# A change to a kernel

A Trainium2 kernel in raw Bass. Each change is traced through the code before it is run; then its result is given, and at the end why.

## The inputs

From the reference program:

~~~python
kernel_name = 'mk_metaformer_d2_conv_nhwc1024_r4_0cff22'
~~~

The reference program's inputs, by name, type and shape:

~~~text
x: float32 [4, 24, 16, 256]
L0_conv_W_qkv: float32 [256, 768]
L0_conv_W_proj: float32 [256, 256]
L0_conv_b_proj: float32 [256]
L0_ffn_gate_w: float32 [256, 8]
L0_ffn_gate_b: float32 [8]
L0_ffn_w1: float32 [8, 256, 1024]
L0_ffn_b1: float32 [8, 1024]
L0_ffn_w2: float32 [8, 1024, 256]
L0_ffn_b2: float32 [8, 256]
L1_conv_W_qkv: float32 [256, 768]
L1_conv_W_proj: float32 [256, 256]
L1_conv_b_proj: float32 [256]
L1_ffn_router_w: float32 [256, 8]
L1_ffn_W1: float32 [8, 256, 1344]
L1_ffn_b1: float32 [8, 1344]
L1_ffn_W2: float32 [8, 672, 256]
L1_ffn_b2: float32 [8, 256]
~~~

## The kernel

This version passes the check below. Parts that the changes do not touch are left out, as marked.

~~~python
from contextlib import ExitStack
import concourse.bass as bass
from concourse import mybir
F32 = mybir.dt.float32
F32R = mybir.dt.float32r
BF16 = mybir.dt.bfloat16
F16 = mybir.dt.float16
I32 = mybir.dt.int32
ALU = mybir.AluOpType
ACT = mybir.ActivationFunctionType
AX = mybir.AxisListType
P = 128
B, N, PIX, C = 4, 24, 16, 256
BN = B * N
TOKENS = B * N * PIX
TILES = TOKENS // P
KC = C // P
HEADS, HD = 16, 16
HPH = P // HD
GROUP = 4
HGROUPS = HEADS // GROUP
NPT = P // PIX
E, TOPK = 8, 2
PAIRS = TILES * TOPK
ACT_TILES = 8
MAX_BLOCKS = (TOKENS * TOPK + E * (P - 1)) // P
MIN_BLOCKS = TOKENS * TOPK // P
TABLE = MAX_BLOCKS + 3
TAB = MAX_BLOCKS + MAX_BLOCKS % 2
ROW_CHUNKS = 4
BUSY_LOAD, BUSY_TOP, BUSY_LIST, BUSY_GATHER, BUSY_LAST, BUSY_CHUNK = 18, 28, 16, 12, 4, 5
XT_BANKS = (2, 3, 7, 0, 1, 4)
# ... lines 33 to 38 stand in the diff
FOLD_MM, FOLD = 3, 7
PIECES = 4
NEG = -1.0e30
BIG_ROW = 4096
GROUPS = PAIRS // 2
TO_BLOCK = 1.5 * 2.0 ** 30
class Ffn:
    def __init__(self, wide, full, tail, first_tiles, chunk):
        self.wide, self.full, self.tail, self.chunk, self.chunks = wide, full, tail, chunk, wide // chunk
        self.kt = full + int(tail > 0)
        self.hidden = full * P + tail
        self.tiles = (slice(0, first_tiles), slice(first_tiles, self.kt))
        self.seed_wide = wide + (0 if tail else C)
FFN = [Ffn(wide=1024, full=8, tail=0, first_tiles=4, chunk=512), Ffn(wide=1344, full=5, tail=32, first_tiles=2, chunk=336)]
STACK_LOW, STACK_BIAS_LOW, STACK_ROWS = 64, 96, 98
WORDS = [KC * f.wide + f.kt * C for f in FFN]
SLOT_WORDS = max(WORDS)
SEED_WIDE = max(f.seed_wide for f in FFN)
LN_EPS = (1e-6, 1e-5)
class LayerSems:
    def __init__(self, sem, L):
        self.conv_in = sem(f"conv_in_{L}")
        self.route_in = sem(f"route_in_{L}")
        self.var = sem(f"var_{L}")
        self.std = sem(f"std_{L}")
        self.rstd = sem(f"rstd_{L}")
        self.xn = sem(f"xn_{L}")
        self.xn_dve = sem(f"xn_dve_{L}")
        self.xnT_mm = sem(f"xnT_mm_{L}")
        self.xnT = sem(f"xnT_{L}")
        self.xm = sem(f"xm_{L}")
        self.qk_mm = sem(f"qk_mm_{L}")
        self.k_sb = sem(f"k_sb_{L}")
        self.qm = sem(f"qm_{L}")
        self.s_mm = sem(f"s_mm_{L}")
        self.sub = sem(f"sub_{L}")
        self.expd = sem(f"expd_{L}")
        self.attn = sem(f"attn_{L}")
        self.v_mm = sem(f"v_mm_{L}")
        self.v = sem(f"v_{L}")
        self.aT_mm = sem(f"aT_mm_{L}")
        self.aT = sem(f"aT_{L}")
        self.av_mm = sem(f"av_mm_{L}")
        self.o_act = sem(f"o_act_{L}")
        self.o_dve = sem(f"o_dve_{L}")
        self.oT_mm = sem(f"oT_mm_{L}")
        self.y_mm = sem(f"y_mm_{L}")
        self.b_added = sem(f"b_added_{L}")
        self.xn2 = sem(f"xn2_{L}")
        self.lg = sem(f"lg_{L}")
        self.top2 = sem(f"top2_{L}")
        self.exp8 = sem(f"exp8_{L}")
        self.cnt_mm = sem(f"cnt_mm_{L}")
        self.gates = sem(f"gates_{L}")
        self.hot_rows = sem(f"hot_rows_{L}")
        self.hot_blk = sem(f"hot_blk_{L}")
        self.tab_mm = sem(f"tab_mm_{L}")
# ... lines 96 to 101 left out
        self.gcol = sem(f"gcol_{L}")
        self.scol = sem(f"scol_{L}")
        self.xT_mm = sem(f"xT_mm_{L}")
# ... lines 105 to 125 left out
def metaformer(nc, x, conv_w, ffn_w, out):
    with ExitStack() as ctx:
        def sb(name, shape, dt=F32):
            return ctx.enter_context(nc.sbuf_tensor(name, shape, dt))
# ... lines 130 to 155 left out
        expert_io = sb("expert_io", [P, KC * TOKENS - PAIRS * P // 2])
# ... lines 157 to 163 left out
        broute = sb("broute", [P, E])
        xn = region_a[:, 0:TILES * C].rearrange("p (i c) -> p i c", i=TILES)
        probs = region_a[0:BN, 0:HEADS * BN].rearrange("p (h m) -> p h m", h=HEADS)
        qmask = region_a[:, 1536:1536 + HEADS * BN].rearrange("p (h n) -> p h n", h=HEADS)
        o_sb = region_a[0:BN, :].rearrange("p (q c) -> p q c", q=PIX)
        xnT = region_b[:, :].rearrange("p (k t) -> p k t", k=KC)
        outT = region_b[:, :].rearrange("p (k n q) -> p k n q", k=KC, q=PIX)
        v_sb = raw[0:BN, 1, 0:PIX * (C + E)].rearrange("p (q c) -> p q c", q=PIX)
        attnT = region_d[0:BN, 0:HEADS * BN].rearrange("p (h n) -> p h n", h=HEADS)
        kT = region_d[:, HEADS * BN:(HEADS + KC) * BN].rearrange("p (k n) -> p k n", k=KC)
        xm = sb("xm", [P, TILES, KC, NPT])
        less_max = sb("less_max", [BN, HEADS])
        row_sum = sb("row_sum", [BN, HEADS])
        stats = sb("stats", [P, TILES, 6])
        mean_var = sb("mean_var", [P, TILES, 2])
        table_out = sb("table_out", [P, 5])
        std = sb("std", [P, TILES])
        eps_col = sb("eps_col", [P, 2])
        rstd = sb("rstd", [P, TILES])
        less_mean = sb("less_mean", [P, TILES])
        xn2 = raw[:, 1, 0:TILES * C].rearrange("p (i c) -> p i c", i=TILES)
        logits = sb("logits", [P, TILES, E])
        all_ones = sb("all_ones", [P, P])
        b_col = sb("b_col", [P, KC])
        b_route = sb("b_route", [P, KC, E])
        b_logit = sb("b_logit", [P, E])
        wprojT = sb("wprojT", [P, KC, C])
        v_logits = sb("v_logits", [BN, PIX, E])
        lg2 = sb("lg2", [P, TILES, E])
        prob8 = sb("prob8", [P, TILES, E])
        past_io = expert_io[:, 2 * C + FFN[1].chunk * 2:]
        cand = past_io[:, 0:TILES * E].rearrange("p (i e) -> p i e", i=TILES)
        m_top = sb("m_top", [P, TOPK, TILES])
        pick = sb("pick", [P, TOPK, TILES, E], BF16)
        nth = sb("nth", [P, TILES, E])
        gate = sb("gate", [P, TOPK, TILES])
        gate_part = sb("gate_part", [P, 3, TOPK, TILES], BF16)
        small = sb("small", [P, 4, TILES])
        incl = sb("incl", [P, E, TILES])
        place = sb("place", [P, E, TILES])
        slot_of = sb("slot_of", [P, TILES, E])
        term = past_io[:, TILES * E:3 * TILES * E].rearrange("p (k i e) -> p k i e", k=TOPK, e=E)
        padded = sb("padded", [P, E])
        slots_of = sb("slots_of", [P, 1 + E])
        first_slot = sb("first_slot", [P, 1 + E])
        endblk = sb("endblk", [P, E])
        slot_f = sb("slot_f", [P, PAIRS])
        blk_slot = sb("blk_slot", [P, PAIRS])
        less_blk = sb("less_blk", [P, PAIRS], BF16)
        less_row = sb("less_row", [P, PAIRS], BF16)
        blk_cmp = sb("blk_cmp", [1, TABLE, E])
        blk_e = sb("blk_e", [1, 4, TABLE])
        tab_e = sb("tab_e", [1, TABLE], I32)
        tab_pieces = sb("tab_pieces", [1, TABLE], I32)
        tab_blocks = sb("tab_blocks", [1, 1], I32)
        id_sb = sb("id_sb", [P, 2, TAB])
# ... lines 220 to 226 stand in the diff
        last_y = [raw[:, 1, (2 * TILES + 2 * n) * P:][:, 0:C] for n in range(2)]
        last_rel = sb("last_rel", [P, 2, TILES])
        gcol = sb("gcol", [P, 1], I32)
        scol = sb("scol", [P, 4], I32)
        ident = sb("ident", [P, P])
        q_mask = sb("q_mask", [P, HPH])
        in_batch = sb("in_batch", [B, BN], BF16)
        other_batch = sb("other_batch", [B, GROUP, BN], BF16)
        after_or_at = sb("after_or_at", [P, P], BF16)
        ones = sb("ones", [P, P], BF16)
        iota_i = sb("iota_i", [P, P], I32)
        iota = sb("iota", [P, P])
        token_i = sb("token_i", [P, TILES], I32)
        token_id = sb("token_id", [P, TOPK, TILES], F16)
        tile_first = sb("tile_first", [P, TILES])
        less_iota = sb("less_iota", [P, P, 2], BF16)
        scan_keep = sb("scan_keep", [P, E, TILES])
        tie_keep = sb("tie_keep", [P, TILES, E])
        busy_in = sb("busy_in", [P, P], BF16)
        token_blk = onehot_blk[:, :, 0, :, :].bitcast(F16)
        xn_dram = nc.dram_tensor("xn_dram", [TOKENS, C], F32).ap()
        x_logits_dram = nc.dram_tensor("x_logits_dram", [BN * PIX, E], F32).ap()
        mid_dram = nc.dram_tensor("mid_dram", [TOKENS, C], F32).ap()
        x_rows = x.rearrange("b n p c -> (b n p) c")
        out_rows = out.rearrange("b n p c -> (b n p) c")
        lay = [LayerSems(sem, L) for L in range(2)]
        made_seq = sem("made_seq")
        const_done = sem("const_done")
        busy_ready = sem("busy_ready")
        fold_mm = sem("fold_mm")
        fold = sem("fold")
        scores_dma = sem("scores_dma")
        rows_mm = sem("rows_mm")
        rows_added = sem("rows_added")
        x_in = [sem(f"x_in{i}") for i in range(4)]
        x_part = sem("x_part")
        last_hot = sem("last_hot")
        stat = sem("stat")
        dve_chain = sem("dve_chain")
        rows_go = sem("rows_go")
        swept = sem("swept")
        seed_dma = sem("seed_dma")
        seed_in = sem("seed_in")
        part_in = [sem(f"part_in{i}") for i in range(PIECES)]
        raw_dma = [sem(f"raw_dma{i}") for i in range(2)]
        block = ctx.enter_context(nc.Block(no_gpsimd_drain=True))
        def pair_of(xT, j):
            return xT[:, :, 2 * j * P:2 * (j + 1) * P].rearrange("p k (i t) -> p i k t", i=2)
        def wait_xn(eng, s, tiles):
            eng.wait_ge(s.xn, min(tiles, ACT_TILES))
            if tiles > ACT_TILES:
                eng.wait_ge(s.xn_dve, tiles - ACT_TILES)
        def register(b):
            return not isinstance(b, int)
        def after(b, n):
            return register(b) or b >= n
        def y_half(half):
            return y_rows[:, half * C:(half + 1) * C]
# ... lines 285 to 292 left out
        def block_count(eng):
            return eng.value_load(tab_blocks[0:1, 0:1], min_val=0, max_val=MAX_BLOCKS - MIN_BLOCKS) + MIN_BLOCKS
        def steps(eng, begin, end_less, blocks, step):
            with eng.Fori(begin, MIN_BLOCKS - end_less) as b:
                step(b)
            with eng.Fori(MIN_BLOCKS - end_less, MAX_BLOCKS - end_less) as b:
                with eng.If(b + end_less < blocks):
                    step(b)
                with eng.Else():
                    eng.nop()
        def block_loop(eng, step, lead, tab=None, gates=None):
            blocks = block_count(eng)
            step(0)
            if gates is not None:
                gates()
            step(1)
            if tab is not None:
                eng.wait_ge(tab, 3)
            steps(eng, 2, lead, blocks, step)
            for n in range(lead, 0, -1):
                step(blocks - n, ahead=False, left=n)
            step(blocks, ahead=False, last=True)
        def piece_range(eng, b):
            if not after(b, 2):
# ... lines 317 to 320 left out
        def for_pieces(eng, pieces, split):
# ... lines 322 to 324 left out
            def piece(i):
                with eng.If(first + i < end):
# ... lines 327 to 332 left out
        def expert_views(w, L, slot):
            f = FFN[L]
            w1 = w[:, slot, 0:KC * f.wide].rearrange("p (k n) -> p k n", k=KC)
            w2 = w[:, slot, KC * f.wide:KC * f.wide + f.kt * C].rearrange("p (k n) -> p k n", k=f.kt)
            return w1, w2
        def seed_row(L, slot):
            wide = FFN[L].seed_wide
            return seed_rows[:, 0:SEED_ROWS * wide].rearrange("p (s n) -> p s n", s=SEED_ROWS)[:, slot, :]
        def piece_parts(L, q, low):
# ... lines 342 to 344 left out
            if tail_words:
                n = C // PIECES
                rows = slice(STACK_LOW, STACK_BIAS_LOW + 1) if low else slice(0, STACK_ROWS)
                parts.append((rows, bass.ds((q % PIECES) * n + PIECES * w, n)))
            return parts
        @block.sync
        def _(sp):
# ... lines 352 to 377 left out
            def load_expert(L, e, half):
                f = FFN[L]
                w1, w2 = expert_views(raw, L, half)
# ... lines 381 to 391 left out
                for part, (to, src, end) in enumerate(parts):
# ... lines 393 to 399 left out
                    done = part_in[part] if e < SLOTS else raw_dma[half]
# ... lines 401 to 404 left out
                    if e >= SLOTS:
                        loads[half] += 1 + len(stacked) * (part == PIECES - 1)
                    if e >= SLOTS + 2 and pieces == -(-f.wide // (WORDS[L] // PIECES)):
                        seed_loaded()
            def expert_loaded(L, half):
                sp.wait_ge(raw_dma[half], 16 * loads[half])
# ... lines 411 to 416 left out
            for L in range(2):
# ... lines 418 to 423 left out
                xn_v = xn_dram.rearrange("(i p) c -> p i c", p=P)
# ... lines 425 to 451 left out
                if L == 0:
# ... lines 453 to 455 left out
                    blocks = block_count(sp)
                    sp.wait_ge(s.gated, blocks)
                    sp.wait_ge(s.added, 16 * (blocks - 2))
# ... lines 459 to 464 left out
        def _(pool):
# ... lines 466 to 475 left out
                                    pattern=[[-HD, HPH]], channel_multiplier=1))
            made(pool.affine_select(out=q_mask[:, :], in_=q_mask[:, :], compare_op=ALU.is_ge, fill=0.0, base=HD - 1,
                                    pattern=[[HD, HPH]], channel_multiplier=-1))
            made(pool.memset(in_batch[:, :], 1.0))
            made(pool.affine_select(out=in_batch[:, :], in_=in_batch[:, :], compare_op=ALU.is_ge, fill=0.0,
                                    base=0, pattern=[[1, BN]], channel_multiplier=-N))
            made(pool.affine_select(out=in_batch[:, :], in_=in_batch[:, :], compare_op=ALU.is_ge, fill=0.0,
                                    base=N - 1, pattern=[[-1, BN]], channel_multiplier=N))
            made(pool.memset(other_batch[:, :, :], 0.0))
            made(pool.affine_select(out=other_batch[:, :, :], in_=other_batch[:, :, :], compare_op=ALU.is_ge, fill=NEG,
                                    base=0, pattern=[[0, GROUP], [1, BN]], channel_multiplier=-N))
            made(pool.affine_select(out=other_batch[:, :, :], in_=other_batch[:, :, :], compare_op=ALU.is_ge, fill=NEG,
                                    base=N - 1, pattern=[[0, GROUP], [-1, BN]], channel_multiplier=N))
            pool.sem_inc(const_done, 1)
            made(pool.memset(after_or_at[:, :], -1.0))
            made(pool.affine_select(out=after_or_at[:, :], in_=after_or_at[:, :], compare_op=ALU.is_ge, fill=0.0,
                                    base=0, pattern=[[-1, P]], channel_multiplier=1))
            made(pool.memset(ones[:, :], 1.0))
            made(pool.iota(iota_i[:, :], pattern=[[1, P]], base=0, channel_multiplier=0))
            made(pool.tensor_copy(iota[:, :], iota_i[:, :]))
            made(pool.iota(token_i[:, :], pattern=[[P, TILES]], base=0, channel_multiplier=0))
            made(pool.tensor_copy(tile_first[:, :], token_i[:, :]))
            made(pool.iota(token_i[:, :], pattern=[[P, TILES]], base=1, channel_multiplier=1))
            for k in range(TOPK):
                made(pool.tensor_copy(token_id[:, k, :], token_i[:, :]))
            for r in range(2):
                made(pool.tensor_scalar(less_iota[:, :, r], iota[:, :], -1.0, None, ALU.mult))
            if SLOT_WORDS > WORDS[0]:
                made(pool.memset(raw[:, :, WORDS[0]:SLOT_WORDS], 0.0))
            made(pool.memset(gather_tab[:, TAB:TABLE], 0))
            made(pool.memset(one_rows[:, :], 1.0))
            made(pool.memset(scan_keep[:, :, :], 1.0))
            made(pool.memset(scan_keep[:, :, 0:1], 0.0))
            made(pool.memset(tie_keep[:, :, :], 1.0))
            made(pool.memset(tie_keep[:, :, 0:1], 0.0))
            made(pool.memset(slots_of[:, 0:1], 0.0))
            pool.sem_inc(const_done, 1)
            for L in range(2):
                s = lay[L]
                w = WORDS[L] // PIECES
                for q in range(PIECES * SLOTS):
                    e, at = q // PIECES, slice((q % PIECES) * w, (q % PIECES + 1) * w)
                    pool.wait_ge(s.first_hi, q + 1)
                    if q == HELD_SPLIT:
                        pool.wait_ge(x_part, L + 1)
                    if L == 1 and q == 0:
                        pool.wait_ge(last_hot, 4)
                        pool.wait_ge(lay[0].moe_done, 1)
                    if FFN[L].tail and q % PIECES == PIECES - 1:
                        at = slice(at.start, WORDS[L] - C)
                        stack = (slice(STACK_LOW, STACK_BIAS_LOW + 1), slice(WORDS[L] - C, WORDS[L]))
                        pool.wait_ge(s.pool_split, q)
                        made(pool.tensor_tensor(w_hi[stack[0], e, stack[1]], raw[stack[0], 0, stack[1]],
                                                w_hi[stack[0], e, stack[1]].bitcast(F32), ALU.subtract))
                    pool.tensor_tensor(w_lo[:, e, at], raw[:, 0, at], w_hi[:, e, at].bitcast(F32), ALU.subtract
                                       ).then_inc(s.pool_split, 1)
                pool.wait_ge(s.pool_split, PIECES * SLOTS)
# ... lines 533 to 547 stand in the diff
                    pool.tensor_copy(scol[:, n:n + 1], col(scatter_tab, b)).then_inc(s.scol, 1)
                    pool.wait_ge(s.scol, b + 1)
                    pool.wait_ge(s.e_sb, b + 1)
                    if after(b, 1):
                        pool.wait_ge(s.added, 16 * b)
                    pool.sem_inc(rows_go, 1)
                    pool.indirect_dma_start(out=acc, out_offset=bass.IndirectOffsetOnAxis(ap=scol[:, n:n + 1], axis=0),
                                            in_=rows, in_offset=None, bounds_check=TOKENS - 1,
# ... lines 556 to 578 stand in the diff
                    with pool.Else():
                        pool.nop()
                if L == 1:
                    for n in range(2):
                        scatter(blocks - 2 + n, last_y[n], 2 + n)
        @block.scalar
        def _(act):
            def high_pieces(L, p, end):
                s, f = lay[L], FFN[L]
                w = WORDS[L] // PIECES
                for q in range(p, end):
                    at = slice((q % PIECES) * w, (q % PIECES + 1) * w)
                    there = (5 if f.tail and q % PIECES == PIECES - 1 else 1) * (q // PIECES + 1)
                    act.wait_ge(part_in[q % PIECES], 16 * (SLOTS * L + there))
                    nc.scalar.copy(w_hi[:, q // PIECES, at], raw[:, 0, at]).then_inc(s.first_hi, 1)
            for L in range(2):
                s, f = lay[L], FFN[L]
                def first_high(p, end):
                    high_pieces(L, p, end)
                def deviations(g, second):
                    act.wait_ge(s.var, TILES * second + 4 * (g + 1))
                    nc.scalar.activation(std[:, 4 * g:4 * g + 4], mean_var[:, 4 * g:4 * g + 4, 1], ACT.Sqrt,
                                         bias=eps_col[:, second:second + 1]).then_inc(s.std, 1)
                def normalise(tiles):
                    act.wait_ge(s.rstd, tiles.start // 4 + 1)
                    for i in tiles:
                        nc.scalar.activation(xn[:, i, :], xres[:, i, :], ACT.Identity,
                                             bias=less_mean[:, i:i + 1], scale=rstd[:, i:i + 1]).then_inc(s.xn, 1)
                def transposed(j):
                    act.wait_ge(s.xnT_mm, j + 1)
                    nc.scalar.copy(pair_of(xnT, j),
                                   bank[XT_BANKS[j]][:, :].rearrange("p (i k t) -> p i k t", i=2, k=KC)
                                   ).then_inc(s.xnT, 1)
                deviations(0, 0)
                normalise(range(0, 4))
                if L == 0:
                    transposed(0)
                deviations(1, 0)
                if L == 1:
                    transposed(0)
                transposed(1)
                ahead = 6 - L
                normalise(range(4, ahead))
                deviations(2, 0)
                normalise(range(ahead, 8))
                for j in range(2, 6):
                    transposed(j)
                def values_out(j):
                    if L == 1 and j == 0:
                        act.wait_ge(lay[0].rows_out, 48)
                    for q in (2 * j, 2 * j + 1):
                        act.wait_ge(s.v_mm, q + 1)
                        nc.scalar.copy(v_sb[:, q, :], bank[V_BANKS[q % 3]][0:BN, 0:C + E]).then_inc(s.v, 1)
                def exponentials(g):
                    act.wait_ge(s.sub, g + 1)
                    for h in range(GROUP * g, GROUP * (g + 1)):
                        o = (h - GROUP * g) * BN
# ... lines 636 to 707 left out
                def xT_high(b):
                    act.wait_ge(s.xT_mm, b + 1)
                    if after(b, 1):
# ... lines 711 to 715 left out
                def seed(b, e, pair):
                    chunks = slice(2 * pair, 2 * pair + 2)
                    act.wait_ge(seed_in, e + (E * L + 1))
                    if after(b, 1):
# ... lines 720 to 722 left out
                def split(q, b):
                    act.wait_ge(s.e_mm, b - 1)
                    act.wait_ge(s.raw_ready, q // PIECES + 1)
                    for rows, at in piece_parts(L, q, 0):
                        copy = nc.scalar.copy(w_hi[rows, (q // PIECES) % SLOTS, at], raw[rows, (q // PIECES) % 2, at])
                    copy.then_inc(s.w_hi, 1)
                def step(b, ahead=True, last=False, left=0):
                    if after(b, 1):
                        for j in range(2):
                            act.wait_ge(s.hT_mm, 2 * b - 1 + j)
                            if f.tail and not register(b) and b == 1 and j == 1:
                                act.wait_ge(s.bias_hot, 1)
                            if after(b, 2):
                                act.wait_ge(s.e_mm, b - 1)
                            part = f.tiles[j]
                            nc.scalar.copy(hT_hi[:, part, :], bank[4 + j][:, 0:(part.stop - part.start) * P]
                                           .rearrange("p (k s) -> p k s", s=P)
                                           ).then_inc(s.hT_hi, 1)
                    if last:
                        return
                    for j in range(2):
                        if L == 0 and j == 1 and ahead:
                            e_next = expert_of(b + 1)
                            pieces = piece_range(act, b)
                        act.wait_ge(s.h_mm, f.chunks * b + j + 1)
                        if L == 0:
                            if after(b, 1):
                                act.wait_ge(s.hT_mm, 2 * b)
                            nc.scalar.activation(h_sb[:, f.chunk * j:f.chunk * (j + 1)], bank[j][:, 0:f.chunk],
                                                 ACT.Silu).then_inc(s.h, 1)
                        else:
                            if after(b, 1):
                                act.wait_ge(s.h, 2 * b)
                            nc.scalar.activation(silu_g[:, f.chunk * j:f.chunk * (j + 1)], bank[2 + j][:, 0:f.chunk],
                                                 ACT.Silu).then_inc(s.silu, 1)
                            if ahead and j == 0:
                                e_next = expert_of(b + 1)
                    if not ahead:
                        return
                    if L == 1:
                        seed(b + 1, e_next, 1)
                        pieces = piece_range(act, b)
                    xT_high(b + 1)
                    seed(b + 1, e_next, 0)
                    if after(b, 2):
                        for_pieces(act, pieces, lambda q: split(q, b))
# ... lines 769 to 773 left out
                block_loop(act, step, 1, s.tab)
                if L == 0:
# ... lines 776 to 782 left out
                    nc.scalar.copy(wprojT[:, :, :], bank[5][:, :].rearrange("p (k c) -> p k c", k=KC)).then_inc(fold, 1)
        @block.vector
        def _(dve):
# ... lines 786 to 790 left out
            for L in range(2):
# ... lines 792 to 897 left out
                for g in range(HGROUPS + 1):
                    if g < HGROUPS:
                        sm_front(g)
                    if L == 0 and g == HGROUPS - 1:
                        dve.wait_ge(fold_mm, 2)
                        nc.vector.tensor_copy(wprojT[:, :, :], bank[5][:, :].rearrange("p (k c) -> p k c", k=KC)
# ... lines 904 to 1030 left out
                nc.vector.tensor_scalar(gather_tab[:, 0:TAB], bank[5][:, 0:TAB], -1.0, 0.0, ALU.add, ALU.max
# ... lines 1032 to 1039 left out
                nc.vector.tensor_scalar(tab_blocks[:, :], endblk[0:1, E - 1:E], -float(MIN_BLOCKS), None, ALU.add
# ... lines 1041 to 1059 left out
                def split(q):
                    dve.wait_ge(s.w_hi, q + 1)
                    slot = (q // PIECES) % SLOTS
                    for n, (rows, at) in enumerate(piece_parts(L, q, 1)):
                        low = (w_lo, w_hi)[n][rows, slot, at]
                        less = nc.vector.tensor_tensor(low, raw[rows, (q // PIECES) % 2, at],
                                                       w_hi[rows, slot, at].bitcast(F32), ALU.subtract)
                    less.then_inc(s.w_lo, 1)
                def gate_bias(b):
                    e = dve.value_load(col(tab_e, b), min_val=0, max_val=E - 1)
                    dve.wait_ge(seed_in, e + (E * L + 1))
                    if after(b, 1):
# ... lines 1072 to 1106 left out
                def tables(b, ahead, last):
                    pieces = piece_range(dve, b) if ahead else None
                    if L == 0 and after(b, 1) and not last:
                        gate_bias(b - 1)
                    return pieces
                def step(b, ahead=True, last=False, left=0):
                    if after(b, 1):
                        for j in range(2):
                            dve.wait_ge(s.hT_hi, 2 * b - 1 + j)
                            part = f.tiles[j]
                            if f.tail and j == 1:
                                rows = slice(f.tail, 2 * f.tail)
                                nc.vector.tensor_tensor(hT_hi[rows, f.full, :], bank[5][rows, 3 * P:4 * P],
                                                        hT_hi[rows, f.full, :].bitcast(F32), ALU.subtract)
# ... lines 1121 to 1127 left out
                    if L == 1 and not last:
                        for j in range(2):
# ... lines 1130 to 1141 left out
                            if ahead and after(b, 2):
# ... lines 1143 to 1147 left out
                    if after(b, 1):
                        dve.wait_ge(s.e_mm, b)
                        if last or left == 1:
                            rows = last_y[int(last)]
                        else:
                            rows = y_sb(b - 1)
                            if after(b, 3):
                                dve.wait_ge(s.added, 16 * (b - 2))
                        if f.tail:
                            nc.vector.tensor_scalar(rows, bank[6][:, 0:C], col(gate_tab, b - 1), None,
                                                    ALU.mult).then_inc(s.e_sb, 1)
                        else:
                            nc.vector.scalar_tensor_tensor(out=rows, in0=bank[6][:, 0:C],
# ... lines 1161 to 1164 left out
                    if ahead and after(b, 2):
                        for_pieces(dve, pieces, split)
                block_loop(dve, step, 1, gates=gates)
        @block.tensor
        def _(pe):
# ... lines 1170 to 1188 left out
            def fold_router(of):
                pe.wait_ge(fold, FOLD * of + 4)
                for k in range(KC):
                    for kd in range(KC):
                        pe.matmul(bank[5][:, k * E:(k + 1) * E], wprojT[:, kd, k * P:(k + 1) * P],
# ... lines 1194 to 1202 left out
            for L in range(2):
# ... lines 1204 to 1278 left out
                    if j >= 4:
                        pe.wait_ge((s.o_act, s.o_dve)[j % 2], (j - 4) // 2 + 1)
                    for h in (2 * j, 2 * j + 1):
                        o = (h - 2 * j) * C
                        mm = pe.matmul(bank[j % 4][0:BN, o:o + C], attnT[:, h, :], v_sb[:, :, h * HD:(h + 1) * HD],
                                       start=True, stop=True)
                    mm.then_inc(s.av_mm, 1)
                for j in range(8):
                    k, q0 = j // 4, 4 * (j % 4)
                    if j % 4 == 0:
                        pe.wait_ge(s.o_act, 2 * (k + 1))
                        pe.wait_ge(s.o_dve, 2 * (k + 1))
                    if j >= 4:
                        pe.wait_ge((s.o_act, s.o_dve)[j % 2], 4 + (j - 4) // 2 + 1)
                    for q in range(4):
                        mm = pe.transpose(bank[4 + j % 4][:, q * BN:(q + 1) * BN], o_sb[:, q0 + q, k * P:(k + 1) * P],
                                          ident[0:BN, 0:BN])
                    mm.then_inc(s.oT_mm, 1)
                def project(j, i, k):
                    n = NPT * (2 * j + i)
                    return pe.matmul(bank[2 * (j % 4) + i][:, 0:C + E], outT[:, k, n:n + NPT, :], wproj[:, k, :],
                                     start=(k == 0), stop=(k == KC - 1))
                pe.wait_ge(s.o_act, 6)
                pe.wait_ge(s.o_dve, 6)
                pe.wait_ge(fold, FOLD * L + 6)
                for i in range(2):
                    project(0, i, 0)
                pe.wait_ge(s.o_act, 8)
                pe.wait_ge(s.o_dve, 8)
                for j in range(6):
                    if j >= 4:
                        pe.wait_ge(s.attn, HGROUPS + j - 3)
                    for i in range(2):
                        for k in range(int(j == 0), KC):
                            mm = project(j, i, k)
                    mm.then_inc(s.y_mm, 1)
                pe.wait_ge(s.attn, HGROUPS + 4)
                keep_busy(BUSY_TOP, 7)
                pe.wait_ge(s.top2, 1)
                if L == 0:
                    pe.wait_ge(const_done, 2)
                for n, m in ((0, after_or_at), (1, ones)):
                    for k in range(TOPK):
                        mm = pe.matmul(bank[4][:, n * E * TILES:(n + 1) * E * TILES], m[:, :],
                                       pick[:, k, :, :].rearrange("p i e -> p e i"), start=(k == 0), stop=(k == TOPK - 1))
                    mm.then_inc(s.cnt_mm, 1)
                keep_busy(BUSY_LIST, 0)
                pe.wait_ge(s.hot_blk, 1)
                for j in range(PAIRS):
                    if j % (PAIRS // ROW_CHUNKS) == 0:
                        pe.wait_ge(s.hot_rows, j // (PAIRS // ROW_CHUNKS) + 1)
                    mm = pe.matmul(bank[5][:, 0:TAB], of_pair(onehot_row, j), of_pair(token_blk, j),
                                   start=(j == 0), stop=(j == PAIRS - 1))
                mm.then_inc(s.tab_mm, 1)
                for n in range(4):
                    pe.matmul(bank[n][:, :], busy_in[:, :],
                              busy_in[:, :].unsqueeze(1).to_broadcast([P, 512 // P, P]), start=True, stop=True
# ... lines 1336 to 1343 stand in the diff
                    else:
                        pe.wait_ge(s.gathered_first, 16)
                    for k in range(KC):
                        mm = pe.transpose(bank[7][:, k * P:(k + 1) * P], rows[:, k * P:(k + 1) * P], ident[:, :])
                    mm.then_inc(s.xT_mm, 1)
                order = (0, 1) if L == 0 else (2, 3, 0, 1)
                def expert_of(b):
                    return pe.value_load(col(tab_e, b), min_val=0, max_val=E - 1)
                def first_product(b, e):
                    pe.wait_ge(s.xT_lo, b + 1)
                    pe.wait_ge(s.w_lo, e * PIECES + PIECES)
                    high, _ = expert_views(w_hi, L, e % SLOTS)
                    low, _ = expert_views(w_lo, L, e % SLOTS)
                    for n, c in enumerate(order):
                        if n % 2 == 0:
                            pe.wait_ge(s.seeded, (L + 1) * b + 1 + n // 2)
                        cs = slice(c * f.chunk, (c + 1) * f.chunk)
                        for k in range(KC):
                            mm = product(bank[c][:, 0:f.chunk], xT_hi[:, k, :], xT_lo[:, k, :], high[:, k, cs],
                                         low[:, k, cs], False, k == KC - 1, onto=True)
                        mm.then_inc(s.h_mm, 1)
                def h_transpose(b):
                    for j in range(2):
                        pe.wait_ge(s.h, 2 * b + 1 + j)
                        if after(b, 1):
                            pe.wait_ge(s.hT_lo, 2 * b - 1 + j)
                        for k in range(f.tiles[j].start, f.tiles[j].stop):
                            rows, o = P, (k - f.tiles[j].start) * P
                            tile = h_sb[:, k * P:(k + 1) * P]
                            if k == f.full:
                                rows = STACK_BIAS_LOW
                                tile = h_sb[:, k * P:k * P + rows]
                            mm = pe.transpose(bank[4 + j][0:rows, o:o + P], tile, ident[:, :])
                        mm.then_inc(s.hT_mm, 1)
                def second_product(b, e):
                    _, high = expert_views(w_hi, L, e % SLOTS)
                    _, low = expert_views(w_lo, L, e % SLOTS)
                    if after(b, 1):
                        pe.wait_ge(s.e_sb, b)
                    for k in range(f.full):
                        for j in range(2):
                            if k == f.tiles[j].start:
                                pe.wait_ge(s.hT_hi, 2 * b + 1 + j)
                        pe.matmul(bank[6][:, 0:C], hT_hi[:, k, :], high[:, k, :], start=(k == 0), stop=False)
                        pe.matmul(bank[6][:, 0:C], hT_hi[:, k, :], low[:, k, :], start=False, stop=False)
                    for k in range(f.full):
                        for j in range(2):
                            if k == f.tiles[j].start:
                                pe.wait_ge(s.hT_lo, 2 * b + 1 + j)
                        mm = pe.matmul(bank[6][:, 0:C], hT_lo[:, k, :], high[:, k, :], start=False, stop=(k == f.kt - 1))
                    if f.tail:
# ... lines 1395 to 1405 stand in the diff
                    first_product(b + 1, e_new)
                blocks = block_count(pe)
                e_old, e_last = expert_of(blocks - 2), expert_of(blocks - 1)
                x_transpose(0, 0)
                first_product(0, expert_of(0))
                pe.wait_ge(s.hot_blk, 4)
                for j in range(PAIRS):
                    mm = pe.matmul(bank[6][:, 0:3 * TAB], of_pair(onehot_row, j), onehot_blk[:, j // 2, 1:4, :, j % 2],
                                   start=(j == 0), stop=(j == PAIRS - 1))
# ... lines 1415 to 1428 stand in the diff
                    for i in range(2):
                        mm = pe.matmul(bank[XT_BANKS[j]][:, i * C:(i + 1) * C], last_hots[n][:, 2 * j + i, :], last_y[n],
                                       start=(n == 0 and i == 0), stop=(n == 1 and i == 1))
                    return mm
                second_product(blocks - 2, e_old)
                h_transpose(blocks - 1)
                if L == 0:
                    pe.wait_ge(last_hot, 2)
                    pe.wait_ge(s.e_sb, blocks - 1)
                    for j in range(EARLY_PAIRS[0]):
                        last_rows(j, 0)
                else:
                    keep_busy(BUSY_LAST, 3)
                second_product(blocks - 1, e_last)
                if L == 0:
                    for j in range(*EARLY_PAIRS):
                        last_rows(j, 0)
                    column_sums(lay[1].route_in, 32)
                    pe.wait_ge(last_hot, 4)
                    pe.wait_ge(s.e_sb, blocks)
                    for j in range(6):
                        if j >= EARLY_PAIRS[1]:
                            last_rows(j, 0)
                        last_rows(j, 1).then_inc(rows_mm, 1)
                        if j == FOLD_PAIR:
                            pe.wait_ge(lay[1].conv_in, 48)
                            pe.wait_ge(fold, FOLD + 1)
                            wproj_transpose()
                    fold_router(1)
_INS = ['x', 'L0_conv_W_qkv', 'L0_conv_W_proj', 'L0_conv_b_proj', 'L0_ffn_gate_w', 'L0_ffn_gate_b', 'L0_ffn_w1',
        'L0_ffn_b1', 'L0_ffn_w2', 'L0_ffn_b2', 'L1_conv_W_qkv', 'L1_conv_W_proj', 'L1_conv_b_proj',
        'L1_ffn_router_w', 'L1_ffn_W1', 'L1_ffn_b1', 'L1_ffn_W2', 'L1_ffn_b2']
def kernel(**inputs):
    import numpy as _np
    import concourse.bacc as _bacc
    from concourse import mybir as _mybir
    from concourse.bass_utils import run_bass_kernel_spmd as _run
    nc = _bacc.Bacc("TRN2", target_bir_lowering=False, num_devices=1)
    arrays, d = {}, {}
    for name in _INS:
        a = _np.ascontiguousarray(inputs[name])
        arrays[f"in_{name}_dram"] = a
        d[name] = nc.dram_tensor(f"in_{name}_dram", a.shape, _mybir.dt.from_np(a.dtype), kind="ExternalInput").ap()
    out = nc.dram_tensor("out_0_dram", (B, N, PIX, C), _mybir.dt.float32, kind="ExternalOutput").ap()
    conv_w = [(d[f'L{n}_conv_W_qkv'], d[f'L{n}_conv_W_proj'], d[f'L{n}_conv_b_proj']) for n in range(2)]
    ffn_w = [(d['L0_ffn_gate_w'], d['L0_ffn_gate_b'], d['L0_ffn_w1'], d['L0_ffn_b1'], d['L0_ffn_w2'], d['L0_ffn_b2']),
             (d['L1_ffn_router_w'], None, d['L1_ffn_W1'], d['L1_ffn_b1'], d['L1_ffn_W2'], d['L1_ffn_b2'])]
    metaformer(nc, d['x'], conv_w, ffn_w, out)
    r = _run(nc, [arrays], core_ids=[0])
    return r.results[0]["out_0_dram"]
~~~

## The check

Each version is built for the chip and then run in the instruction-level simulator with its race detector on. The run must end, and the outputs must be finite and agree with the reference within bounds. A version can fail by a data race, a semaphore race, a deadlock, NaN or inf, wrong values, a read of memory that it has not written, or a refusal by the build. The simulator fills memory that was never written with NaN and refuses most reads of bytes that still belong to an earlier tile.

## Change 1, to the kernel above

~~~diff
--- before.py
+++ after.py
@@ -33,6 +33,7 @@
 EARLY_PAIRS = (1, 2)
 FOLD_PAIR = 1
 HELD_SPLIT = 10
+AHEAD = 3
 SLOTS = 3
 SEED_ROWS = 4
 V_BANKS = (6, 7, 4)
@@ -220,7 +221,7 @@
         gather_tab = sb("gather_tab", [P, TABLE], I32)
         scatter_tab = sb("scatter_tab", [P, TABLE], I32)
         gate_tab = sb("gate_tab", [P, TABLE])
-        xg = expert_io[:, 0:2 * C]
+        xg = [expert_io[:, n * C:(n + 1) * C] for n in range(2)] + [wprojT[:, n, :] for n in range(KC)]
         y_rows = region_b[:, KC * TOKENS - PAIRS * P // 2:KC * TOKENS - PAIRS * P // 2 + 2 * C]
         silu_g = expert_io[:, 2 * C:2 * C + FFN[1].chunk * 2]
         last_hots = [raw[:, 1, n * TILES * P:(n + 1) * TILES * P].rearrange("p (i t) -> p i t", i=TILES) for n in range(2)]
@@ -533,15 +534,17 @@
                 acc = (mid_dram, out_rows)[L]
                 pool.wait_ge(s.rows_out, 3 * 16)
                 pool.wait_ge(s.tab, 1)
-                def gather(b, half):
+                def gather(b, slot):
+                    if after(b, 4):
+                        pool.wait_ge(s.xT_mm, b - 3)
                     if after(b, 2):
-                        pool.wait_ge(s.xT_mm, b - 1)
                         pool.wait_ge(s.gathered, 16 * (b - 1))
+                    if after(b, AHEAD):
                         pool.tensor_copy(gcol[:, :], col(gather_tab, b)).then_inc(s.gcol, 1)
-                        pool.wait_ge(s.gcol, b - 1)
+                        pool.wait_ge(s.gcol, b - (AHEAD - 1))
                         pool.sem_inc(rows_go, 1)
-                    rows = gcol[:, :] if after(b, 2) else gather_tab[:, b:b + 1]
-                    pool.indirect_dma_start(out=xg[:, half * C:(half + 1) * C], out_offset=None, in_=xn_dram,
+                    rows = gcol[:, :] if after(b, AHEAD) else gather_tab[:, b:b + 1]
+                    pool.indirect_dma_start(out=xg[slot], out_offset=None, in_=xn_dram,
                                             in_offset=bass.IndirectOffsetOnAxis(ap=rows, axis=0)
                                             ).then_inc(s.gathered if after(b, 1) else s.gathered_first, 16)
                 def scatter(b, rows, n):
@@ -556,23 +559,26 @@
                                             oob_is_err=False, compute_op=ALU.add).then_inc(s.added, 16)
                 gather(0, 0)
                 gather(1, 1)
+                gather(2, 2)
                 pool.wait_ge(s.store, 3 * 16)
-                def step(b, half=0):
-                    gather(b + 2, half)
+                def step(b, n):
+                    gather(b + AHEAD, (n + AHEAD) % 4)
                     if after(b, 1):
-                        scatter(b - 1, y_half(1 - half), 1 - half)
+                        scatter(b - 1, y_half((n - 1) % 2), (n - 1) % 2)
                 pool.wait_ge(s.tab, 2)
                 blocks = block_count(pool)
-                step(0)
+                step(0, 0)
                 pool.wait_ge(s.tab, 3)
                 step(1, 1)
-                with pool.Fori(2, MIN_BLOCKS - 2, 2) as b:
-                    step(b)
-                    step(b + 1, 1)
-                for n in range(MIN_BLOCKS - 2, MAX_BLOCKS - 1):
+                with pool.Fori(2, MIN_BLOCKS - 6, 4) as b:
+                    for n in range(4):
+                        step(b + n, 2 + n)
+                for n in range(MIN_BLOCKS - 6, MIN_BLOCKS - AHEAD):
+                    step(n, n)
+                for n in range(MIN_BLOCKS - AHEAD, MAX_BLOCKS - 1):
                     with pool.If(blocks > n + 1):
-                        with pool.If(blocks > n + 2):
-                            gather(n + 2, n % 2)
+                        with pool.If(blocks > n + AHEAD):
+                            gather(n + AHEAD, (n + AHEAD) % 4)
                         with pool.Else():
                             pool.nop()
                         scatter(n - 1, y_half((n - 1) % 2), (n - 1) % 2)
@@ -1336,8 +1342,8 @@
                               ).then_inc(swept, 1)
                 keep_busy(BUSY_GATHER, 7)
                 pe.wait_ge(s.tab, 2)
-                def x_transpose(b, half):
-                    rows = xg[:, half * C:(half + 1) * C]
+                def x_transpose(b, slot):
+                    rows = xg[slot]
                     if after(b, 1):
                         pe.wait_ge(s.gathered, 16 * b)
                         pe.wait_ge(s.xT_lo, b)
@@ -1395,11 +1401,11 @@
                         mm = pe.matmul(bank[6][:, 0:C], hT_hi[0:STACK_ROWS, f.full, :], high[0:STACK_ROWS, f.full, :],
                                        start=False, stop=True)
                     mm.then_inc(s.e_mm, 1)
-                def step(b, half):
+                def step(b, slot):
                     if after(b, 1):
                         e_old = expert_of(b - 1)
                     e_new = expert_of(b + 1)
-                    x_transpose(b + 1, half)
+                    x_transpose(b + 1, slot)
                     if after(b, 1):
                         second_product(b - 1, e_old)
                     h_transpose(b)
@@ -1415,14 +1421,14 @@
                 mm.then_inc(s.tab_mm, 1)
                 step(0, 1)
                 pe.wait_ge(s.tab, 3)
-                step(1, 0)
-                with pe.Fori(2, MIN_BLOCKS - 2, 2) as b:
-                    step(b, 1)
-                    step(b + 1, 0)
-                with pe.Fori(MIN_BLOCKS - 2, MAX_BLOCKS, 2) as b:
-                    for n in range(2):
+                step(1, 2)
+                with pe.Fori(2, MIN_BLOCKS - 2, 4) as b:
+                    for n in range(4):
+                        step(b + n, (3 + n) % 4)
+                with pe.Fori(MIN_BLOCKS - 2, MAX_BLOCKS - 2, 4) as b:
+                    for n in range(4):
                         with pe.If(b + n + 1 < blocks):
-                            step(b + n, 1 - n)
+                            step(b + n, (3 + n) % 4)
                         with pe.Else():
                             pe.nop()
                 def last_rows(j, n):
~~~

### Trace

1. The diff, in order.
   - It adds `AHEAD = 3`.
   - `xg` becomes a list of four [128, 256] fp32 slots: two in `expert_io`, and two that are `wprojT[:, 0, :]` and `wprojT[:, 1, :]`.
   - `gather` takes a slot. Its waits on `xT_mm` and `gcol` change, and `rows_go` and `gcol` now start at block 3.
   - `gather(2, 2)` is added before the `store` wait, and `step` gathers `b + AHEAD`.
   - The Pool loops become a Fori by 4, three plain steps and a conditional tail.
   - `x_transpose` and the PE `step` take a slot, and both PE loops go by 4.

2. Constants. TOKENS = 1536 and TILES = 12. MAX_BLOCKS = (3072 + 1016) // 128 = 31, MIN_BLOCKS = 24, TABLE = 34, TAB = 32. No SBUF is allocated, since `wprojT` with shape [P, KC, C] already exists. Each slot is 256 contiguous fp32 values per partition, the width of a row of `xn_dram`.

3. Pool loops by hand.
   - `step(0, 0)` gathers block 3 into slot 3. `step(1, 1)` gathers 4 into slot 0 and scatters 0 from `y_half(0)`.
   - `Fori(2, 18, 4)` runs b = 2, 6, 10, 14. At b = 2, n = 0, `step(2, 2)` gathers 5 into slot 1 and scatters 1 from `y_half(1)`. At b = 14, n = 3, `step(17, 5)` gathers 20 into slot (5+3)%4 = 0, and 20 % 4 = 0.
   - Plain steps 18, 19, 20 gather 21, 22, 23, which always exist because there are at least 24 blocks.
   - The tail n = 21..29 gathers 24..32 only if `blocks > n + AHEAD`, and scatters n - 1 if `blocks > n + 1`. With 24 blocks, n = 21 and 22 scatter 20 and 21, leaving 22 and 23 as the two last rows. With 31, gathers end at 30 and scatters at 28.
   - Block 32 is built but never taken, and column 32 is inside 34.
   - Every block is gathered once.

4. PE loops by hand.
   - `x_transpose(0, 0)` comes first. `step(0, 1)` transposes 1 and `step(1, 2)` transposes 2.
   - `Fori(2, 22, 4)` runs b = 2, 6, 10, 14, 18. Step 2 transposes block 3 from slot (3+0)%4 = 3, step 3 block 4 from slot 0, and step 21 block 22 from slot (3+3)%4 = 2.
   - `Fori(22, 29, 4)` runs b = 22 and 26, covering steps 22..29 under `b + n + 1 < blocks`. Step 22 takes block 23 from slot 3, and step 29 takes block 30 from slot 2.
   - Is step 30 missing? It would need 31 < blocks, which never holds. The slots agree with Pool's block modulo 4 throughout.

5. Can a gather overwrite a slot that PE still reads? Block b reuses the slot of b - 4. `pool.wait_ge(s.xT_mm, b - 3)` with `mm.then_inc(s.xT_mm, 1)` per block means transposes 0..b-4 are done. For gather(4) the wait is 1, which is x_transpose(0). For gather(5) it is 2. The increment sits on the last transpose, and the Trainium skill states that TensorE matmuls complete in program order, so both halves have been read. Closed.

6. Can `gathered` be met by a mixture of transfers? The Trainium skill warns that two DMAs in flight on one semaphore can fill each other's count. Gather(0) has `gathered_first`. Gather(2) waits for 16, gather(3) for 32, and gather(b) for 16(b-1), so every earlier counted transfer has landed before the next is issued. One counted transfer is in flight at a time, and PE's `gathered` wait of 16b means exactly block b.

7. Is `gcol` overwritten while a gather reads it? It has one column. Gather(3) copies it after `gathered` ≥ 32; gather(2) read `gather_tab[:, 2:3]` instead. For b ≥ 4, the 16(b-1) wait proves that the previous gather, the previous reader of `gcol`, is finished. The count `b - (AHEAD - 1)` gives 1 for b = 3 and 2 for b = 4, one increment per copy. The direct read in gather(2) comes after `s.tab` ≥ 1, the same wait that covers columns 0 and 1, and `gather_tab[:, 0:TAB]` is one write.

8. Who else uses `wprojT`?
   - Layer 0: DVE copies into it near the last softmax group, and `fold_router` on PE reads it before `pe.wait_ge(fold, FOLD * L + 6)`, the projection, `y_mm`, `top2`, counting and `tab`. Pool gathers only after `tab`, so PE's earlier reads lie behind that chain.
   - End of layer 0: ACT copies the next layer's transpose into `wprojT`. PE issues `wproj_transpose()` after `second_product(blocks - 1)`, hence after every `x_transpose`, each of which waited for its gather. The ACT lines just before the copy are left out, but the copied bank 5 is produced by that PE work.
   - Layer 1: `fold_router(1)` is queued on PE before layer 1's projections and counting, so layer 1's gather(2) follows its reads through `tab`. The DVE copy is guarded by `L == 0` and cannot fall onto gathered rows.
   - `wprojT` is not needed in its folded form afterwards in the printed lines, so overwriting it loses nothing.

9. Can the longer lookahead deadlock? Pool's step b waits for transpose b - 1, where the old step waited for transpose b. Transpose b - 1 is issued in PE step b - 2, ahead of `second_product(b - 3)`. DVE's row reuse needs `added` 16(b-2) at its step b, for scatters already queued by Pool. The new wait asks for less progress, and gather(2)'s wait needs only gather(1). No cycle appears.

10. Was moving gather(2) ahead of `pool.wait_ge(s.store, 3 * 16)` unsafe? It reads `xn_dram` behind `rows_out` ≥ 48 and writes `wprojT`. The store wait still precedes every scatter.

11. `rows_go` loses one increment per layer. No printed line waits on it. Its other uses, if any, are in omitted lines, so no fault can be founded on it. Unrolling by four adds register expressions of the kind already used in the by-two loops.

12. Weighing. Slot modulo, counts and loop ends agree, with no fault found. The riskiest access is the gather into `wprojT` against ACT's later refill. PE order from the last `x_transpose` to `wproj_transpose()` closes it, and before it the `tab` chain. The forecast is that the version should pass, the residual doubt being omitted lines.

Verdict before the run: it passes the check (chance of passing: 86 in 100).

### Result

The version passed the check.

## Why change 1 passed

A near version was refused by the build:

~~~text
AssertionError: ran out of SBUF while allocating tensor iota (dt.float32[128, 128]); need 512B, have 192B (base=229152, top=229344)
  line 1482, in kernel: metaformer(nc, d['x'], conv_w, ffn_w, out)
  line 240, in metaformer: iota = sb("iota", [P, P])
  line 130, in sb: return ctx.enter_context(nc.sbuf_tensor(name, shape, dt))
~~~

From that version to this one:

~~~diff
--- before.py
+++ after.py
@@ -222,6 +222,5 @@
         scatter_tab = sb("scatter_tab", [P, TABLE], I32)
         gate_tab = sb("gate_tab", [P, TABLE])
-        xg_more = sb("xg_more", [P, 2 * C])
-        xg = [rows[:, n * C:(n + 1) * C] for rows in (expert_io, xg_more) for n in range(2)]
+        xg = [expert_io[:, n * C:(n + 1) * C] for n in range(2)] + [wprojT[:, n, :] for n in range(KC)]
         y_rows = region_b[:, KC * TOKENS - PAIRS * P // 2:KC * TOKENS - PAIRS * P // 2 + 2 * C]
         silu_g = expert_io[:, 2 * C:2 * C + FFN[1].chunk * 2]
@@ -537,8 +536,9 @@
                 pool.wait_ge(s.tab, 1)
                 def gather(b, slot):
+                    if after(b, 4):
+                        pool.wait_ge(s.xT_mm, b - 3)
+                    if after(b, 2):
+                        pool.wait_ge(s.gathered, 16 * (b - 1))
                     if after(b, AHEAD):
-                        if after(b, 4):
-                            pool.wait_ge(s.xT_mm, b - 3)
-                        pool.wait_ge(s.gathered, 16 * (b - 1))
                         pool.tensor_copy(gcol[:, :], col(gather_tab, b)).then_inc(s.gcol, 1)
                         pool.wait_ge(s.gcol, b - (AHEAD - 1))
@@ -1426,5 +1426,5 @@
                     for n in range(4):
                         step(b + n, (3 + n) % 4)
-                with pe.Fori(MIN_BLOCKS - 2, MAX_BLOCKS, 4) as b:
+                with pe.Fori(MIN_BLOCKS - 2, MAX_BLOCKS - 2, 4) as b:
                     for n in range(4):
                         with pe.If(b + n + 1 < blocks):
~~~

The ring of four slots needs two more row slots of [128, 256] fp32. As new tensors these cost 2 × 1024 = 2048 bytes per partition. The near version bought them with `xg_more = sb("xg_more", [P, 2 * C])`. The message says that `iota` then needed 512 B and had 192 B, because 229344 − 229152 = 192. The build's allocation limit decides that case, and the rule comes from the message.

This version takes slots 2 and 3 from `wprojT[:, n, :] for n in range(KC)`, bytes that `wprojT = sb("wprojT", [P, KC, C])` already holds, so the change allocates nothing.

The reuse is sound only if no one needs those bytes meanwhile. Gathers start after `pool.wait_ge(s.tab, 1)`, and PE waits on `fold` before its projections and so before its routing work (the layer 0 call of `fold_router` is left out). The refill for layer 1 uses `wproj_transpose()`, which PE issues after `second_product(blocks - 1, e_last)`, behind every `x_transpose`. `fold_router(1)` is queued on PE ahead of layer 1's routing, and so ahead of layer 1's gathers. Slot reuse is guarded by `pool.wait_ge(s.xT_mm, b - 3)`. The Trainium skill's TensorE page says that matmuls complete in program order, so that count shows that the block four earlier has been read. Behaviour on a chip was not run.

The trace in hindsight. The forecast was right. Step 2 (no new allocation) together with step 8 (the owners of `wprojT`) decided it, and steps 5 to 7 closed slot reuse, the semaphore count and `gcol`. Recounted: Pool's conditional tail covers n = 21 to 29 and PE's covers steps 22 to 29; gather 5 waits for `xT_mm` at 2. Step 8 rested partly on left-out lines, namely where `fold_router` is called in layer 0 and what ACT waits for before its copy. Step 11 left the missing `rows_go` increment open. For the simulated run, the pass settles both.

To carry over. When a deeper gather ring takes its extra slots from an existing tensor because SBUF is nearly full, list every later reader and refill of that tensor in each layer, and find the queue order or wait that places it before the first gather or after the last transpose.
